# A change to a kernel

A Trainium2 kernel in raw Bass. Each change is traced through the code before it is run; then its result is given, and at the end why.

## The inputs

From the reference program:

~~~python
kernel_name = 'mk_adaln_d2_jaxref_r4_1f09a2'
~~~

The reference program's inputs, by name, type and shape:

~~~text
L0_attn_x: float32 [8, 512, 256]
L0_attn_W_ret: float32 [256, 256]
L0_attn_b_ret: float32 [256]
L0_attn_ln1_scale: float32 [256]
L0_attn_ln1_bias: float32 [256]
L0_attn_W1: float32 [256, 1024]
L0_attn_b1: float32 [1024]
L0_attn_W2: float32 [1024, 256]
L0_attn_b2: float32 [256]
L0_attn_ln2_scale: float32 [256]
L0_attn_ln2_bias: float32 [256]
L0_ffn_gate_w: float32 [256, 8]
L0_ffn_w1: float32 [8, 256, 128]
L0_ffn_b1: float32 [8, 128]
L0_ffn_w2: float32 [8, 128, 256]
L0_ffn_b2: float32 [8, 256]
L0_c: float32 [8, 256]
L0_wmod: float32 [256, 1536]
L1_attn_q_w: float32 [256, 256]
L1_attn_q_b: float32 [256]
L1_attn_k_w: float32 [256, 256]
L1_attn_k_b: float32 [256]
L1_attn_v_w: float32 [256, 256]
L1_attn_v_b: float32 [256]
L1_attn_o_w: float32 [256, 256]
L1_attn_o_b: float32 [256]
L1_attn_qn_scale: float32 [256]
L1_attn_kn_scale: float32 [256]
L1_ffn_sg_w: float32 [512, 256]
L1_ffn_su_w: float32 [512, 256]
L1_ffn_sd_w: float32 [256, 512]
L1_ffn_router_w: float32 [8, 256]
L1_ffn_routing_bias: float32 [8]
L1_ffn_wg: float32 [8, 512, 256]
L1_ffn_wu: float32 [8, 512, 256]
L1_ffn_wd: float32 [8, 256, 512]
L1_c: float32 [8, 256]
L1_wmod: float32 [256, 1536]
~~~

## The kernel

This version passes the check below. Parts that the changes do not touch are left out, as marked.

~~~python
from contextlib import ExitStack
import concourse.bass as bass
from concourse import mybir
F32 = mybir.dt.float32
F32R = mybir.dt.float32r
BF16 = mybir.dt.bfloat16
F16 = mybir.dt.float16
ALU = mybir.AluOpType
ACT = mybir.ActivationFunctionType
AX = mybir.AxisListType.X
P = 128
B, S, D = 8, 512, 256
NT = S // P
KC = D // P
F0 = 1024
MC = F0 // P
E = 8
F1 = 512
IC = F1 // P
H, HD = 16, 16
SA, CA, SB, CB = range(4)
# ... lines 22 to 24 left out
SIG_SCALE = 2.0 ** 14
HEAD, REST = 0, 1
PASSES = ((HEAD, HEAD), (HEAD, REST), (REST, HEAD))
def product(pe, out, terms):
    steps = [(left, right, i, j) for left, right in terms for i, j in PASSES]
    for n, (left, right, i, j) in enumerate(steps):
        last = pe.matmul(out, left(i), right(j), start=n == 0, stop=n == len(steps) - 1)
    return last
class Core:
# ... lines 34 to 36 left out
        self.hT = self.sb("hT", [P, KC, B, S])
        self.logits = self.sb("logits", [P, B, NT, E])
# ... lines 39 to 41 left out
        self.gate = self.sb("gate", [P, B, D])
        self.ident = self.sb("ident", [P, P])
# ... lines 44 to 48 left out
        self.passed = self.sem("passed")
    def sb(self, name, shape, dt=F32, ctx=None):
        return (ctx or self.ctx).enter_context(self.nc.sbuf_tensor(name, shape, dt))
    def sem(self, name):
        sem = self.nc.alloc_semaphore(name)
# ... lines 54 to 169 left out
    def gather(self, tile, tiles=range(NT)):
        for t in tiles:
            last = self.nc.vector.bn_stats(self.stats[:, t, :], tile(t))
        if t == NT - 1:
            last.then_inc(self.stats_done, 1)
    def aggregate(self, dve, b):
        dve.drain()
        for t in range(NT):
            last = self.nc.vector.bn_aggr(self.moments[:, t, :], self.stats[:, t, :])
        last.then_inc(self.moments_done, 1)
    def invert(self, pool, b):
        pool.wait_ge(self.moments_done, b + 1)
        self.nc.gpsimd.tensor_tensor(self.shifted[:], self.moments[:, :, 1], self.eps, ALU.add).then_inc(
            self.shifted_done, 1)
        pool.wait_ge(self.shifted_done, b + 1)
        self.nc.gpsimd.tensor_tensor(self.inv_std[:], self.shifted[:], self.c.neg_half[:, 0:NT], ALU.pow).then_inc(
            self.inv_done, 1)
    def apply(self, dve, b, to, tile, done):
        dve.wait_ge(self.inv_done, b + 1)
        for t in range(NT):
            last = self.nc.vector.tensor_scalar(to[:, t, :], tile(t), self.moments[:, t, 0:1], self.inv_std[:, t:t + 1],
                                                ALU.subtract, ALU.mult)
        last.then_inc(done, 1)
def transposes(pe, c, to, tiles):
    for k in range(KC):
        for t in range(NT):
            last = pe.transpose(to[:, k, t * P:(t + 1) * P], tiles[:, t, k * P:(k + 1) * P], c.ident[:])
    return last
def rows_of(ps, t):
    return ps[:, t // 2, (t % 2) * D:(t % 2 + 1) * D]
def retention_part(c, a, w_ret, w_in, w_out):
    nc = c.nc
    with ExitStack() as ctx:
        def sb(name, shape, dt=F32):
            return c.sb(name, shape, dt, ctx)
# ... lines 205 to 207 left out
        half, eps = sb("half", [P, S]), sb("ln_eps", [P, NT])
# ... lines 209 to 218 left out
        gate_scale, gate_bias, y_scaled = sb("gate_scale", [P, D]), sb("gate_bias", [P, D]), sb("y_scaled", [P, NT, D])
# ... lines 220 to 223 left out
        tables_loaded, tables_set, b_out_head = c.sem("tables_loaded"), c.sem("tables_set"), c.sem("b_out_head")
        xn_done, xT_done, h0_done, h0_split = c.sem("xn_done"), c.sem("xT_done"), c.sem("h0_done"), c.sem("h0_split")
        ret_done, sig_done, average_done = c.sem("ret_done"), c.sem("sig_done"), c.sem("average_done")
        sum_done, sumT_done, n1_done, n1T_done = c.sem("sum_done"), c.sem("sumT_done"), c.sem("n1_done"), c.sem("n1T_done")
        h1_done, h1_split, in_done, g_done = c.sem("h1_done"), c.sem("h1_split"), c.sem("in_done"), c.sem("g_done")
        hidden_split, out_done = c.sem("hidden_split"), c.sem("out_done")
        gate_rows_done, x_biased, scaled_done, x_done = (c.sem("gate_rows_done"), c.sem("x_biased"),
                                                         c.sem("scaled_done"), c.sem("x_done"))
        next_done, nextT_done = c.sem("next_done"), c.sem("nextT_done")
        next_h_done, hT_kept = c.sem("next_h_done"), c.sem("hT_kept")
        logits_done, logits_kept, sums_read = c.sem("logits_done"), c.sem("logits_kept"), c.sem("sums_read")
        COLUMNS = (("b_ret", b_ret), ("ln1_scale", ln1_scale), ("ln1_bias", ln1_bias), ("b_in", b_in))
        ROWS = (("L0_attn_ln2_scale", ln2_scale), ("L0_attn_ln2_bias", ln2_bias))
        N_TABLES = 16 * (len(COLUMNS) + len(ROWS) + 2)
# ... lines 238 to 343 left out
                def next_by_feature(b):
                    pe.wait_ge(next_done, b + 1)
                    transposes(nc.tensor, c, tp_ps, xn_next).then_inc(nextT_done, 1)
                def route(b):
                    pe.wait_ge(next_h_done, b + 1)
                    for t in range(NT):
                        for k in range(KC):
                            last = nc.tensor.matmul(tp_ps[:, 0, t * E:(t + 1) * E], h[:, k, t * P:(t + 1) * P],
                                                    gate_w[:, k, :], start=k == 0, stop=k == KC - 1)
                    last.then_inc(logits_done, 1)
# ... lines 354 to 421 left out
                def iteration(b, first=False, final=False):
                    gelu(b, range(0, 7))
                    if not first:
                        tail(b - 1)
                    gelu(b, range(7, MC))
                    if not final:
                        front(b + 1, first)
# ... lines 429 to 497 left out
                def keep_logits(b):
                    dve.wait_ge(c.start, 1)
                    dve.wait_ge(logits_done, b + 1)
                    nc.vector.tensor_copy(c.logits[:, b], tp_ps[:, 0, 0:NT * E].rearrange("p (t e) -> p t e", t=NT)
                                          ).then_inc(logits_kept, 1)
# ... lines 503 to 553 left out
        scaled, heads_done, rests_done = c.sem(name + "_scaled"), c.sem(name + "_heads"), c.sem(name + "_rests")
# ... lines 555 to 602 left out
        logits, coef = c.logits[:].rearrange("p b t e -> p (b t) e"), c.coef[:].rearrange("p b t e -> p (b t) e")
# ... lines 604 to 631 left out
        def sb(name, shape, dt=F32):
            return c.sb("e0_" + name, shape, dt, ctx)
        b_up, b_down, ones, eps = sb("b_up", [P, E]), sb("b_down", [E, D]), sb("ones", [P, 1]), sb("eps", [P, NT])
        norm = Norm(c, ctx, "e0_norm", eps[:])
        h_parts, coef = sb("h_parts", [P, 2, KC, S], F32R), sb("coef", [P, NT, E])
        coefT, acc, y = sb("coefT", [E, S]), sb("acc", [P, NT, D]), sb("y", [P, NT, D])
# ... lines 638 to 762 left out
def attention_part(c, a, w_qk, w_v, w_o):
    nc = c.nc
    PAIRS = H // 2
    VW = 3 * HD + 1
    with ExitStack() as ctx:
        def sb(name, shape, dt=F32):
            return c.sb("at_" + name, shape, dt, ctx)
        qk_bias, v_bias, o_bias = sb("qk_bias", [P, 2 * D]), sb("v_bias", [P, D]), sb("o_bias", [P, D])
        cos, sin, router_w = sb("cos", [P, NT, HD]), sb("sin", [P, NT, HD]), sb("router_w", [P, KC, E])
        eps, rms_eps = sb("eps", [P, NT]), sb("rms_eps", [P, B * NT])
        norm = Norm(c, ctx, "at_norm", eps[:])
        mean_square, inv_rms = sb("mean_square", [P, B * NT]), sb("inv_rms", [P, B, NT])
        h_parts = sb("h_parts", [P, 2, KC, S], F32R)
# ... lines 776 to 787 stand in the diff
        (tables_loaded, tables_set, ms_done, inv_rms_done, head_done, h_split, qk_done, v_done, qk_scaled, v_kept,
         cos_done, rot_done, sin_done, qk_head_done, qk_split, qkT_done, qkT_kept, v1_done, v_split, score_done, sig_done, sig_head_done,
         sig_split, av_done, sum_done, inv_done, heads_done, oT_done, o_head_done, o_split, proj_done, gated,
# ... lines 791 to 796 left out
        N_TABLES = 16 * 6
        def by_head(t):
            return wide[:, t % 2, :].rearrange("p (i h c d) -> p i h c d", i=2, h=H, c=4)
        def heads_of(v):
            return v.rearrange("p (h d) -> p h d", d=HD)
        with nc.Block() as block:
            @block.sync
            def _(sp):
                for name, to, n in (("qk_bias", qk_bias, 2 * D), ("L1_attn_v_b", v_bias, D), ("L1_attn_o_b", o_bias, D)):
                    sp.dma_start(to[:], a[name].unsqueeze(0).broadcast_to([P, n])).then_inc(tables_loaded, 16)
                sp.dma_start(cos[:], a["cos"]).then_inc(tables_loaded, 16)
                sp.dma_start(sin[:], a["sin"]).then_inc(tables_loaded, 16)
                sp.dma_start(router_w[:], a["router_w"].rearrange("(k p) e -> p k e", p=P)).then_inc(tables_loaded, 16)
# ... lines 810 to 815 stand in the diff
                nc.gpsimd.tensor_tensor(inv_rms[:].rearrange("p b t -> p (b t)"), mean_square[:], c.neg_half[:],
                                        ALU.pow).then_inc(inv_rms_done, 1)
# ... lines 818 to 878 stand in the diff
                        for k in (2 * j, 2 * j + 1):
                            last = nc.tensor.matmul(sc_ps[:, k, :], qkT[base:base + 64, 1, pair, k * P:(k + 1) * P],
# ... lines 881 to 887 stand in the diff
                        at = (n % 2) * 256 + t * 64
                        for k in range(NT):
                            for part in (sig_head, sig_rest):
                                last = nc.tensor.matmul(o_ps[:, (n // 2) % 2, at:at + VW],
                                                        part[:, n % 2, k, t * P:(t + 1) * P], v_parts[:, k, n, :],
# ... lines 893 to 977 stand in the diff
                    nc.vector.scalar_tensor_tensor(out=qk[:, buf, :], in0=a_ps[:, buf, :],
                                                   scalar=inv_rms[:, b, t:t + 1], in1=qk_bias[:], op0=ALU.mult,
                                                   op1=ALU.add).then_inc(qk_scaled, 1)
                    dve.wait_ge(qk_scaled, NT * b + t + 1)
                    src = qk[:, buf, :].rearrange("p (h d two) -> p h d two", two=2, d=HD // 2)
                    to = turned[:, buf, :].rearrange("p (h d two) -> p h d two", two=2, d=HD // 2)
                    sines = sin[:, t, :].rearrange("p (d two) -> p d two", two=2)
                    for i in range(2):
                        last = nc.vector.tensor_tensor(to[:, :, :, i], src[:, :, :, 1 - i],
# ... lines 987 to 999 stand in the diff
                    src = rotated[:, t % 2, :].rearrange("p (i h d) -> p i h d", i=2, d=HD)
                    to, of = by_head(t).bitcast(F32R), by_head(t)
                    nc.vector.tensor_tensor(to[:, 0, :, 1:4:2, :], src[:, 0].unsqueeze(2).broadcast_to([P, H, 2, HD]),
# ... lines 1003 to 1008 stand in the diff
                    buf = pair % 2
                    nc.vector.tensor_reduce(o_sum[:, buf].rearrange("p n t d -> p (n t) d"),
                                            got[:, :, 0:3 * HD].rearrange("p n (c d) -> p n d c", c=3), AX, ALU.add)
                    nc.vector.tensor_scalar(denom[:, buf, :], got[:, :, 3 * HD], SUM_EPS * SIG_SCALE, None,
                                            ALU.add).then_inc(sum_done, 1)
                    dve.wait_ge(sum_done, PAIRS * b + pair + 1)
                    nc.vector.reciprocal(inv_denom[:, buf, :], denom[:, buf, :]).then_inc(inv_done, 1)
                    dve.wait_ge(inv_done, PAIRS * b + pair + 1)
                    to = rows[:, :, 2 * pair * HD:(2 * pair + 2) * HD].rearrange("p t (n d) -> p n t d", n=2)
                    for n in range(2):
                        last = nc.vector.tensor_tensor(to[:, n], o_sum[:, buf, n],
# ... lines 1020 to 1070 stand in the diff
    with ExitStack() as ctx:
        weight_sum, inv_sum = c.sb("route_weight_sum", [P, N], ctx=ctx), c.sb("route_inv_sum", [P, N], ctx=ctx)
        biased, probs, count, chosen = (c.sb("route_" + n, [P, N, E], ctx=ctx)
# ... lines 1074 to 1076 left out
        logits, coef = c.logits[:].rearrange("p b t e -> p (b t) e"), c.coef[:].rearrange("p b t e -> p (b t) e")
# ... lines 1078 to 1097 left out
def silu_experts_part(c, a, out):
    nc = c.nc
    NX = E + 1
    CHUNK = (2 * KC * F1 + IC * D) // B
    with ExitStack() as ctx:
        def sb(name, shape, dt=F32):
            return c.sb("e1_" + name, shape, dt, ctx)
        raw, w = sb("raw", [P, B, CHUNK]), sb("w", [P, 2, 2, B, CHUNK], F32R)
        h_parts, hidden = sb("h_parts", [P, 2, KC, S], F32R), sb("hidden", [P, 2, IC, S], F32R)
        silu, gu = sb("silu", [P, 2, S]), sb("gu", [P, 2, S])
        acc, coef = sb("acc", [P, B, NT, D]), sb("coef", [P, NX * B, NT])
# ... lines 1109 to 1124 left out
        with nc.Block() as block:
# ... lines 1126 to 1137 left out
            def _(pe):
                def step(n, buf, chunks):
                    pe.wait_ge(w_split, chunks)
                    pe.wait_ge(h_split, n + 1)
                    for i in range(IC):
                        if i >= 2:
                            pe.wait_ge(gu_done, IC * n + i - 1)
                        for which, ps, done in ((0, gate_ps, gate_done), (1, up_ps, up_done)):
# ... lines 1146 to 1152 stand in the diff
                            for m, (p, r) in enumerate(PASSES):
                                last = nc.tensor.matmul(down_ps[:, t, 0:D], hidden[:, p, i, t * P:(t + 1) * P],
                                                        down_rows(buf, r, i), start=i == 0 and m == 0,
                                                        stop=i == IC - 1 and m == 2)
                    last.then_inc(down_done, 1)
# ... lines 1158 to 1164 left out
            def _(act):
                def split_weight_heads(b, buf):
                    nc.scalar.activation(w[:, buf, HEAD, b], raw[:, b], ACT.Copy).then_inc(w_head_done, 1)
                def head_of_h(b):
                    nc.scalar.activation(h_parts[:, HEAD], c.hT[:, :, b, :], ACT.Copy).then_inc(h_head_done, 1)
                def step(n, b, buf, after, more_weights):
                    def silu_of(i):
# ... lines 1172 to 1178 stand in the diff
                        act.wait_ge(gu_done, IC * n + i + 1)
                        nc.scalar.activation(hidden[:, HEAD, i, :], gu[:, i % 2, :], ACT.Copy).then_inc(hidden_head_done, 1)
                    if after is not None:
                        act.wait_ge(up_done, IC * (n + 1))
# ... lines 1183 to 1199 left out
            def _(dve):
                def split_weight_rests(m, b, buf):
                    dve.wait_ge(w_head_done, m + 1)
                    nc.vector.tensor_tensor(w[:, buf, REST, b], raw[:, b], w[:, buf, HEAD, b].bitcast(F32),
                                            ALU.subtract).then_inc(w_split, 1)
                def rest_of_h(n, b):
                    dve.wait_ge(h_head_done, n + 1)
                    nc.vector.tensor_tensor(h_parts[:, REST], c.hT[:, :, b, :], h_parts[:, HEAD].bitcast(F32),
# ... lines 1208 to 1214 stand in the diff
                                                ALU.mult).then_inc(gu_done, 1)
                    times_up(0)
                    for i in range(IC):
# ... lines 1218 to 1226 left out
                    dve.wait_ge(down_done, n + 1)
                    for t in range(NT):
                        last = nc.vector.scalar_tensor_tensor(out=acc[:, b, t, :], in0=down_ps[:, t, 0:D],
                                                              scalar=coef[:, n, t:t + 1], in1=acc[:, b, t, :],
# ... lines 1231 to 1242 stand in the diff
                dve.drain()
                for b in range(B):
                    split_weight_rests(b, b, 0)
# ... lines 1246 to 1276 left out
            w_qk = c.sb("w_qk", [P, 2, KC, 2 * D], F32R, weights)
            w_v = c.sb("w_v", [P, 2, KC, D], F32R, weights)
# ... lines 1279 to 1307 left out
    for gate, up, down in [tuple(i["L1_ffn_" + n] for n in ("sg_w", "su_w", "sd_w"))] + [
            tuple(i["L1_ffn_" + n][e] for n in ("wg", "wu", "wd")) for e in range(E)]:
# ... lines 1310 to 1332 left out
~~~

## The check

Each version is built for the chip and then run in the instruction-level simulator with its race detector on. The run must end, and the outputs must be finite and agree with the reference within bounds. A version can fail by a data race, a semaphore race, a deadlock, NaN or inf, wrong values, a read of memory that it has not written, or a refusal by the build. The simulator fills memory that was never written with NaN and refuses most reads of bytes that still belong to an earlier tile. The race detector takes semaphore waits and drains, with what follows from them, as order. Queue order serves between TensorE's matmuls and transposes, except in the row-tile case below; on another engine it does not order a compute instruction's write after an earlier compute instruction's read, whatever the distance. It also counts as data races, when nothing orders them, two engines on one PSUM bank and 32-partition quadrant, reads included; two matmuls from different row tiles of one tiling mode into one bank and quadrant; and two Pool instructions in which different Q7 cores both read or both write the same 16 partitions, the cores being counted from each operand's start partition. A wait on an engine's compute instruction covers its earlier compute instructions. Most reads of SBUF or PSUM bytes last written under another tensor's name are refused, padding included.

## Change 1, to the kernel above

~~~diff
--- before.py
+++ after.py
@@ -776,12 +776,17 @@
         qk, turned, rotated = sb("qk", [P, 2, 2 * D]), sb("turned", [P, 2, 2 * D]), sb("rotated", [P, 2, 2 * D])
         wide = sb("wide", [P, 2, 4 * S])
         qkT = sb("qkT", [P, 2, PAIRS, S], F32R)
-        v, v_left = sb("v", [P, NT, D]), sb("v_left", [P, NT, D])
+        v = sb("v", [P, NT, D])
         v_parts = sb("v_parts", [P, NT, H, VW], BF16)
-        sig_head, sig_rest = sb("sig_head", [P, 2, NT, S], F16), sb("sig_rest", [P, 2, NT, S], F16)
+        sig_head_mem, sig_rest_mem = sb("sig_head", [P, 2 * NT * D]), sb("sig_rest", [P, 2 * NT * D])
+        sig_head = sig_head_mem[:].bitcast(F16).rearrange("p (u t s) -> p u t s", u=2, t=NT)
+        sig_rest = sig_rest_mem[:].bitcast(F16).rearrange("p (u t s) -> p u t s", u=2, t=NT)
+        v_left = sig_head_mem[:, 0:NT * D].rearrange("p (t d) -> p t d", t=NT)
+        gated_rows = sig_rest_mem[:, 0:NT * D].rearrange("p (t d) -> p t d", t=NT)
+        h = sig_rest_mem[:, NT * D:].rearrange("p (k s) -> p k s", k=KC)
         o_sum, denom, inv_denom = sb("o_sum", [P, 2, 2, NT, HD]), sb("denom", [P, 2, 2 * NT]), sb("inv_denom", [P, 2, 2 * NT])
+        o_parts = sb("o_parts", [P, 2, KC, S], F32R)
         rows, gate_bias = sb("rows", [P, NT, D]), sb("gate_bias", [P, D])
-        h = qk[:].rearrange("p k s -> p k s")
         a_ps = c.psum("at_a_ps", 2, ctx)
         sc_ps = c.psum("at_sc_ps", 4, ctx)
         o_ps = c.psum("at_o_ps", 2, ctx)
@@ -810,6 +815,65 @@
                 sp.dma_start(c.gate[:], c.gates_dram[1, 0].unsqueeze(0).broadcast_to([P, B, D])).then_inc(c.constants, 16)
             @block.gpsimd
             def _(pool):
+                vh = v[:].rearrange("p t (h d) -> p (t h) d", d=HD)
+                left = v_left.rearrange("p t (h d) -> p (t h) d", d=HD)
+                v_sources = (vh, left, left)
+                def v_part(part):
+                    return v_parts[:, :, :, part * HD:(part + 1) * HD].rearrange("p t h d -> p (t h) d")
+                def bias_x(b):
+                    nc.gpsimd.tensor_tensor(gate_bias[:], c.gate[:, b, :], o_bias[:], ALU.mult).then_inc(gb_done, 1)
+                    pool.wait_ge(c.start, 1)
+                    pool.wait_ge(gb_done, b + 1)
+                    nc.gpsimd.tensor_tensor(c.x[:, b], c.x[:, b], gate_bias[:].unsqueeze(1).broadcast_to([P, NT, D]),
+                                            ALU.add).then_inc(x_biased, 1)
+                def times_cos(b, t):
+                    pool.wait_ge(qk_scaled, NT * b + t + 1)
+                    nc.gpsimd.tensor_tensor(heads_of(rotated[:, t % 2, :]), heads_of(qk[:, t % 2, :]),
+                                            cos[:, t, :].unsqueeze(1).broadcast_to([P, 2 * H, HD]),
+                                            ALU.mult).then_inc(cos_done, 1)
+                def keep_v_part(b, part):
+                    if part == 0:
+                        pool.wait_ge(v_kept, 2 * (b + 1))
+                        if not (isinstance(b, int) and b == 0):
+                            pool.wait_ge(av_done, H * b)
+                    else:
+                        pool.wait_ge(v1_done, 2 * b + part)
+                    pool.sem_inc(c.passed, 1)
+                    nc.gpsimd.tensor_copy(v_part(part), v_sources[part]).then_inc(v_split, 1)
+                def left_of_v(b, part):
+                    pool.wait_ge(v_split, 3 * b + part + 1)
+                    nc.gpsimd.tensor_tensor(left, v_sources[part], v_part(part), ALU.subtract).then_inc(v1_done, 1)
+                def sigmoid_heads(b, n):
+                    for j in range(2):
+                        if j == 0 and n == 0:
+                            pool.wait_ge(v_split, 3 * (b + 1))
+                        if j == 0 and n >= 2:
+                            pool.wait_ge(av_done, H * b + n - 1)
+                        pool.wait_ge(sig_done, 2 * (H * b + n) + j + 1)
+                        pool.sem_inc(c.passed, 1)
+                        nc.gpsimd.tensor_scalar(sig_head[:, n % 2, 2 * j:2 * j + 2].rearrange("p t s -> p (t s)"),
+                                                wide[:, n % 2, 2 * j * S:(2 * j + 2) * S],
+                                                SIG_SCALE, 1.0, ALU.mult, ALU.mult).then_inc(sig_head_done, 1)
+                def iteration(b, after):
+                    for n in range(H):
+                        sigmoid_heads(b, n)
+                        if n == 0:
+                            bias_x(b)
+                        if after is not None and n in (10, 11):
+                            times_cos(after, n - 10)
+                    if after is not None:
+                        keep_v_part(after, 0)
+                        left_of_v(after, 0)
+                        times_cos(after, 2)
+                        keep_v_part(after, 1)
+                        times_cos(after, 3)
+                        left_of_v(after, 1)
+                    norm.invert(pool, b)
+                    if after is not None:
+                        keep_v_part(after, 2)
+                    pool.wait_ge(c.start, 1)
+                    pool.wait_ge(next_done, b + 1)
+                    nc.gpsimd.tensor_copy(c.hT[:, :, b, :], h).then_inc(hT_kept, 1)
                 pool.memset(eps[:], LN_EPS)
                 pool.memset(v_parts[:, :, :, VW - 1], 1.0).then_inc(tables_set, 1)
                 pool.wait_ge(ms_done, 1)
@@ -818,61 +882,46 @@
                 pool.wait_ge(tables_loaded, N_TABLES)
                 pool.wait_ge(c.constants, 48)
                 pool.wait_ge(tables_set, 1)
-                with pool.Fori(0, B) as b:
-                    nc.gpsimd.tensor_tensor(gate_bias[:], c.gate[:, b, :], o_bias[:], ALU.mult).then_inc(gb_done, 1)
-                    pool.wait_ge(c.start, 1)
-                    pool.wait_ge(gb_done, b + 1)
-                    nc.gpsimd.tensor_tensor(c.x[:, b], c.x[:, b], gate_bias[:].unsqueeze(1).broadcast_to([P, NT, D]),
-                                            ALU.add).then_inc(x_biased, 1)
-                    for t in range(NT):
-                        pool.wait_ge(qk_scaled, NT * b + t + 1)
-                        nc.gpsimd.tensor_tensor(heads_of(rotated[:, t % 2, :]), heads_of(qk[:, t % 2, :]),
-                                                cos[:, t, :].unsqueeze(1).broadcast_to([P, 2 * H, HD]),
-                                                ALU.mult).then_inc(cos_done, 1)
-                    pool.wait_ge(v_kept, 2 * (b + 1))
-                    pool.sem_inc(c.passed, 1)
-                    vh = v[:].rearrange("p t (h d) -> p (t h) d", d=HD)
-                    left = v_left[:].rearrange("p t (h d) -> p (t h) d", d=HD)
-                    for part, src in ((0, vh), (1, left), (2, left)):
-                        to = v_parts[:, :, :, part * HD:(part + 1) * HD].rearrange("p t h d -> p (t h) d")
-                        nc.gpsimd.tensor_copy(to, src).then_inc(v_split, 1)
-                        if part < 2:
-                            pool.wait_ge(v_split, 3 * b + part + 1)
-                            nc.gpsimd.tensor_tensor(left, src, to, ALU.subtract).then_inc(v1_done, 1)
-                            pool.wait_ge(v1_done, 2 * b + part + 1)
-                            pool.sem_inc(c.passed, 1)
-                    for n in range(H):
-                        if n >= 2:
-                            pool.wait_ge(av_done, H * b + n - 1)
-                        pool.wait_ge(sig_done, 2 * (H * b + n + 1))
-                        pool.sem_inc(c.passed, 1)
-                        nc.gpsimd.tensor_scalar(sig_head[:, n % 2].rearrange("p t s -> p (t s)"), wide[:, n % 2, :],
-                                                SIG_SCALE, 1.0, ALU.mult, ALU.mult).then_inc(sig_head_done, 1)
-                    norm.invert(pool, b)
-                    pool.wait_ge(c.start, 1)
-                    pool.wait_ge(next_done, b + 1)
-                    nc.gpsimd.tensor_copy(c.hT[:, :, b, :], h).then_inc(hT_kept, 1)
+                for t in range(NT):
+                    times_cos(0, t)
+                for part in range(3):
+                    keep_v_part(0, part)
+                    if part < 2:
+                        left_of_v(0, part)
+                with pool.Fori(0, B - 1) as b:
+                    iteration(b, b + 1)
+                iteration(B - 1, None)
             @block.tensor
             def _(pe):
-                def project(t):
-                    cols = slice(t * P, (t + 1) * P)
-                    product(nc.tensor, a_ps[:, t % 2, :],
-                            [(lambda i, k=k: h_parts[:, i, k, cols], lambda j, k=k: w_qk[:, j, k, :])
-                             for k in range(KC)]).then_inc(qk_done, 1)
-                    last = product(nc.tensor, rows_of(o_ps, t),
-                                   [(lambda i, k=k: h_parts[:, i, k, cols], lambda j, k=k: w_v[:, j, k, :])
+                def values(b, t):
+                    if t == 0:
+                        pe.wait_ge(h_split, b + 1)
+                    last = product(nc.tensor, rows_of(a_ps, t),
+                                   [(lambda i, k=k: h_parts[:, i, k, t * P:(t + 1) * P], lambda j, k=k: w_v[:, j, k, :])
                                     for k in range(KC)])
                     if t % 2:
                         last.then_inc(v_done, 1)
-                def by_feature(t):
-                    for i in range(2):
-                        for pair in range(PAIRS):
-                            n = i * PAIRS + pair
-                            last = nc.tensor.transpose(sc_ps[:, n // 4, (n % 4) * P:(n % 4 + 1) * P],
-                                                       wide[:, t % 2, n * P:(n + 1) * P], c.ident[:])
-                    last.then_inc(qkT_done, 1)
+                def queries_keys(b, t):
+                    if t < 2:
+                        pe.wait_ge(v_kept, 2 * b + t + 1)
+                    product(nc.tensor, a_ps[:, t % 2, :],
+                            [(lambda i, k=k: h_parts[:, i, k, t * P:(t + 1) * P], lambda j, k=k: w_qk[:, j, k, :])
+                             for k in range(KC)]).then_inc(qk_done, 1)
+                def by_feature(b, t, i):
+                    if i == 1:
+                        pe.wait_ge(qk_split, NT * b + t + 1)
+                        if t:
+                            pe.wait_ge(qkT_kept, NT * b + t)
+                    for pair in range(PAIRS):
+                        n = i * PAIRS + pair
+                        last = nc.tensor.transpose(sc_ps[:, n // 4, (n % 4) * P:(n % 4 + 1) * P],
+                                                   wide[:, t % 2, n * P:(n + 1) * P], c.ident[:])
+                    if i == 0:
+                        last.then_inc(qkT_done, 1)
                 def scores(b, n):
                     base, pair = 64 * (n % 2), n // 2
+                    if n == 0:
+                        pe.wait_ge(qkT_kept, NT * (b + 1))
                     for j in range(2):
                         if n >= 1:
                             pe.wait_ge(sig_done, 2 * (H * b + n) + j - 1)
@@ -881,7 +930,9 @@
                                                     qkT[base:base + 64, 0, pair, :], start=True, stop=True)
                         last.then_inc(score_done, 1)
                 def attend(b, n):
-                    pe.wait_ge(sig_split, H * b + n + 1)
+                    if n == 0:
+                        pe.wait_ge(v_split, 3 * (b + 1))
+                    pe.wait_ge(sig_split, 2 * (H * b + n + 1))
                     if n % 2 == 0 and n >= 4:
                         pe.wait_ge(heads_done, PAIRS * b + n // 2 - 1)
                     for t in range(NT):
@@ -893,85 +944,154 @@
                                                         start=k == 0 and part is sig_head,
                                                         stop=k == NT - 1 and part is sig_rest)
                     last.then_inc(av_done, 1)
-                pe.wait_ge(tables_loaded, N_TABLES)
-                pe.wait_ge(tables_set, 1)
-                with pe.Fori(0, B) as b:
-                    pe.wait_ge(h_split, b + 1)
-                    project(0)
-                    project(1)
+                def output_by_feature(b):
+                    pe.wait_ge(heads_done, PAIRS * (b + 1))
+                    transposes(nc.tensor, c, sc_ps, rows).then_inc(oT_done, 1)
+                def project(b):
                     for t in range(NT):
-                        pe.wait_ge(qk_split, NT * b + t + 1)
-                        if t:
-                            pe.wait_ge(qkT_kept, NT * b + t)
-                        by_feature(t)
-                        if t < 2:
-                            if t == 0:
-                                pe.wait_ge(v_kept, 2 * b + 1)
-                            project(t + 2)
-                    pe.wait_ge(qkT_kept, NT * (b + 1))
-                    scores(b, 0)
-                    for n in range(H):
-                        if n + 1 < H:
-                            scores(b, n + 1)
-                        if n == 0:
-                            pe.wait_ge(v_split, 3 * (b + 1))
-                        attend(b, n)
-                    pe.wait_ge(heads_done, PAIRS * (b + 1))
-                    transposes(nc.tensor, c, a_ps, rows).then_inc(oT_done, 1)
-                    pe.wait_ge(o_split, b + 1)
-                    for t in range(NT):
-                        last = product(nc.tensor, rows_of(sc_ps, t),
-                                       [(lambda i, k=k: h_parts[:, i, k, t * P:(t + 1) * P],
+                        last = product(nc.tensor, rows_of(o_ps, t),
+                                       [(lambda i, k=k: o_parts[:, i, k, t * P:(t + 1) * P],
                                          lambda j, k=k: w_o[:, j, k, :]) for k in range(KC)])
                     last.then_inc(proj_done, 1)
+                def next_by_feature(b):
                     pe.wait_ge(xn_done, b + 1)
-                    transposes(nc.tensor, c, a_ps, rows).then_inc(xT_done, 1)
+                    transposes(nc.tensor, c, o_ps, rows).then_inc(xT_done, 1)
+                def route(b):
                     pe.wait_ge(next_done, b + 1)
                     for t in range(NT):
                         for k in range(KC):
                             last = nc.tensor.matmul(o_ps[:, 0, t * E:(t + 1) * E], h[:, k, t * P:(t + 1) * P],
                                                     router_w[:, k, :], start=k == 0, stop=k == KC - 1)
                     last.then_inc(logits_done, 1)
+                def early(b, n):
+                    if 2 <= n < 6:
+                        values(b, n - 2)
+                    elif n in (7, 8):
+                        queries_keys(b, n - 7)
+                def iteration(b, after):
+                    for n in range(H):
+                        if n + 2 < H:
+                            scores(b, n + 2)
+                        attend(b, n)
+                        if after is not None:
+                            early(after, n)
+                    if after is None:
+                        output_by_feature(b)
+                        pe.wait_ge(o_split, b + 1)
+                        project(b)
+                        next_by_feature(b)
+                        route(b)
+                        return
+                    by_feature(after, 0, 1)
+                    output_by_feature(b)
+                    queries_keys(after, 2)
+                    pe.wait_ge(o_split, b + 1)
+                    by_feature(after, 0, 0)
+                    project(b)
+                    by_feature(after, 1, 1)
+                    by_feature(after, 1, 0)
+                    queries_keys(after, 3)
+                    for t in (2, 3):
+                        by_feature(after, t, 1)
+                        by_feature(after, t, 0)
+                    next_by_feature(b)
+                    scores(after, 0)
+                    route(b)
+                    scores(after, 1)
+                    pe.wait_ge(logits_kept, b + 1)
+                pe.wait_ge(tables_loaded, N_TABLES)
+                pe.wait_ge(tables_set, 1)
+                for t in range(NT):
+                    values(0, t)
+                for t in range(NT):
+                    if t >= 2:
+                        by_feature(0, t - 2, 1)
+                        by_feature(0, t - 2, 0)
+                    queries_keys(0, t)
+                for t in (2, 3):
+                    by_feature(0, t, 1)
+                    by_feature(0, t, 0)
+                scores(0, 0)
+                scores(0, 1)
+                with pe.Fori(0, B - 1) as b:
+                    iteration(b, b + 1)
+                iteration(B - 1, None)
             @block.scalar
             def _(act):
-                with act.Fori(0, B) as b:
+                def head_of_h(b):
+                    if not (isinstance(b, int) and b == 0):
+                        act.wait_ge(c.start, 1)
+                        act.wait_ge(qk_done, NT * b)
                     nc.scalar.activation(h_parts[:, HEAD], c.hT[:, :, b, :], ACT.Copy).then_inc(head_done, 1)
-                    for t in range(NT):
-                        act.wait_ge(rot_done, NT * b + t + 1)
-                        if t >= 2:
-                            act.wait_ge(qkT_done, NT * b + t - 1)
-                        src = rotated[:, t % 2, :].rearrange("p (i h d) -> p i h d", i=2, d=HD)
-                        to = by_head(t).bitcast(F32R)
-                        nc.scalar.activation(to[:, 0, :, 0:3:2, :], src[:, 0].unsqueeze(2).broadcast_to([P, H, 2, HD]),
-                                             ACT.Copy)
-                        nc.scalar.activation(to[:, 1, :, 0:2, :], src[:, 1].unsqueeze(2).broadcast_to([P, H, 2, HD]),
-                                             ACT.Copy).then_inc(qk_head_done, 1)
-                        act.wait_ge(qkT_done, NT * b + t + 1)
-                        for n in range(4):
-                            last = nc.scalar.activation(
-                                qkT[:, n // 2, (n % 2) * 4:(n % 2) * 4 + 4, t * P:(t + 1) * P],
-                                sc_ps[:, n, :].rearrange("p (g s) -> p g s", g=4), ACT.Copy)
-                        last.then_inc(qkT_kept, 1)
-                    for n in range(H):
+                def queries_keys_heads(b, t):
+                    act.wait_ge(rot_done, NT * b + t + 1)
+                    if t >= 2:
+                        act.wait_ge(qkT_done, NT * b + t - 1)
+                    elif not (isinstance(b, int) and b == 0):
+                        act.wait_ge(sig_split, 2 * (H * b - 1 + t))
+                    src = rotated[:, t % 2, :].rearrange("p (i h d) -> p i h d", i=2, d=HD)
+                    to = by_head(t).bitcast(F32R)
+                    nc.scalar.activation(to[:, 0, :, 0:3:2, :], src[:, 0].unsqueeze(2).broadcast_to([P, H, 2, HD]),
+                                         ACT.Copy)
+                    nc.scalar.activation(to[:, 1, :, 0:2, :], src[:, 1].unsqueeze(2).broadcast_to([P, H, 2, HD]),
+                                         ACT.Copy).then_inc(qk_head_done, 1)
+                def keep_by_feature(b, t):
+                    act.wait_ge(qkT_done, NT * b + t + 1)
+                    for n in range(4):
+                        last = nc.scalar.activation(
+                            qkT[:, n // 2, (n % 2) * 4:(n % 2) * 4 + 4, t * P:(t + 1) * P],
+                            sc_ps[:, n, :].rearrange("p (g s) -> p g s", g=4), ACT.Copy)
+                    last.then_inc(qkT_kept, 1)
+                def sigmoids(b, n):
+                    for j in range(2):
                         if n >= 2:
-                            act.wait_ge(sig_split, H * b + n - 1)
-                        for j in range(2):
-                            act.wait_ge(score_done, 2 * (H * b + n) + j + 1)
-                            nc.scalar.activation(wide[:, n % 2, j * 2 * S:(j + 1) * 2 * S],
-                                                 sc_ps[:, 2 * j:2 * j + 2, :].rearrange("p n s -> p (n s)"),
-                                                 ACT.Sigmoid, scale=float(HD) ** -0.5).then_inc(sig_done, 1)
+                            act.wait_ge(sig_split, 2 * (H * b + n - 2) + j + 1)
+                        act.wait_ge(score_done, 2 * (H * b + n) + j + 1)
+                        nc.scalar.activation(wide[:, n % 2, j * 2 * S:(j + 1) * 2 * S],
+                                             sc_ps[:, 2 * j:2 * j + 2, :].rearrange("p n s -> p (n s)"),
+                                             ACT.Sigmoid, scale=float(HD) ** -0.5).then_inc(sig_done, 1)
+                def output_head(b):
                     act.wait_ge(oT_done, b + 1)
-                    nc.scalar.activation(h_parts[:, HEAD], a_ps[:], ACT.Copy).then_inc(o_head_done, 1)
+                    nc.scalar.activation(o_parts[:, HEAD], sc_ps[:, 0:KC, :], ACT.Copy).then_inc(o_head_done, 1)
+                def modulate(b):
                     act.wait_ge(c.start, 1)
                     act.wait_ge(xT_done, b + 1)
                     for k in range(KC):
-                        last = nc.scalar.activation(h[:, k, :], a_ps[:, k, :], ACT.Identity,
+                        last = nc.scalar.activation(h[:, k, :], o_ps[:, k, :], ACT.Identity,
                                                     bias=c.mod[:, 1, SB, k, bass.ds(b, 1)],
                                                     scale=c.mod[:, 1, CB, k, bass.ds(b, 1)])
                     last.then_inc(next_done, 1)
+                def iteration(b, after):
+                    for n in range(H):
+                        sigmoids(b, n)
+                        if after is not None and n == 1:
+                            head_of_h(after)
+                    if after is not None:
+                        queries_keys_heads(after, 0)
+                    output_head(b)
+                    if after is not None:
+                        queries_keys_heads(after, 1)
+                        keep_by_feature(after, 0)
+                        queries_keys_heads(after, 2)
+                        keep_by_feature(after, 1)
+                        queries_keys_heads(after, 3)
+                        keep_by_feature(after, 2)
+                        keep_by_feature(after, 3)
+                    modulate(b)
+                head_of_h(0)
+                for t in range(NT):
+                    queries_keys_heads(0, t)
+                    keep_by_feature(0, t)
+                with act.Fori(0, B - 1) as b:
+                    iteration(b, b + 1)
+                iteration(B - 1, None)
             @block.vector
             def _(dve):
-                def scale_and_turn(b, t):
+                def rest_of_h(b):
+                    dve.wait_ge(head_done, b + 1)
+                    nc.vector.tensor_tensor(h_parts[:, REST], c.hT[:, :, b, :], h_parts[:, HEAD].bitcast(F32),
+                                            ALU.subtract).then_inc(h_split, 1)
+                def rotate(b, t):
                     dve.wait_ge(c.start, 1)
                     dve.wait_ge(qk_done, NT * b + t + 1)
                     buf = t % 2
@@ -987,13 +1107,15 @@
                                                        sines[:, :, i].unsqueeze(1).broadcast_to([P, 2 * H, HD // 2]),
                                                        ALU.mult)
                     last.then_inc(sin_done, 1)
+                def add_turned(b, t):
+                    buf = t % 2
                     dve.wait_ge(sin_done, NT * b + t + 1)
                     dve.wait_ge(cos_done, NT * b + t + 1)
                     nc.vector.tensor_tensor(rotated[:, buf, :], rotated[:, buf, :], turned[:, buf, :],
                                             ALU.add).then_inc(rot_done, 1)
                 def keep_values(b, half):
                     dve.wait_ge(v_done, 2 * b + half + 1)
-                    nc.vector.tensor_tensor(v[:, 2 * half:2 * half + 2, :], o_ps[:, half, :].rearrange("p (t d) -> p t d", t=2),
+                    nc.vector.tensor_tensor(v[:, 2 * half:2 * half + 2, :], a_ps[:, half, :].rearrange("p (t d) -> p t d", t=2),
                                             v_bias[:].unsqueeze(1).broadcast_to([P, 2, D]), ALU.add).then_inc(v_kept, 1)
                 def rests(b, t):
                     dve.wait_ge(qk_head_done, NT * b + t + 1)
@@ -1003,6 +1125,13 @@
                                             of[:, 0, :, 0:3:2, :], ALU.subtract)
                     nc.vector.tensor_tensor(to[:, 1, :, 2:4, :], src[:, 1].unsqueeze(2).broadcast_to([P, H, 2, HD]),
                                             of[:, 1, :, 0:2, :], ALU.subtract).then_inc(qk_split, 1)
+                def sigmoid_rests(b, n):
+                    for j in range(2):
+                        dve.wait_ge(sig_head_done, 2 * (H * b + n) + j + 1)
+                        nc.vector.scalar_tensor_tensor(out=sig_rest[:, n % 2, 2 * j:2 * j + 2].rearrange("p t s -> p (t s)"),
+                                                       in0=wide[:, n % 2, 2 * j * S:(2 * j + 2) * S], scalar=SIG_SCALE,
+                                                       in1=sig_head[:, n % 2, 2 * j:2 * j + 2].rearrange("p t s -> p (t s)"),
+                                                       op0=ALU.mult, op1=ALU.subtract).then_inc(sig_split, 1)
                 def sum_parts(b, pair):
                     dve.wait_ge(av_done, H * b + 2 * pair + 2)
                     got = o_ps[:, pair % 2, :].rearrange("p (n w) -> p n w", w=64)
@@ -1020,51 +1149,83 @@
                                                        inv_denom[:, buf, n * NT:(n + 1) * NT].unsqueeze(2).broadcast_to(
                                                            [P, NT, HD]), ALU.mult)
                     last.then_inc(heads_done, 1)
+                def output_rest(b):
+                    dve.wait_ge(o_head_done, b + 1)
+                    nc.vector.tensor_tensor(o_parts[:, REST], sc_ps[:, 0:KC, :], o_parts[:, HEAD].bitcast(F32),
+                                            ALU.subtract).then_inc(o_split, 1)
+                def update_x(b):
+                    dve.wait_ge(proj_done, b + 1)
+                    nc.vector.tensor_tensor(gated_rows, o_ps[:].rearrange("p n (t d) -> p (n t) d", d=D),
+                                            c.gate[:, b, :].unsqueeze(1).broadcast_to([P, NT, D]),
+                                            ALU.mult).then_inc(gated, 1)
+                    dve.wait_ge(c.start, 1)
+                    dve.wait_ge(gated, b + 1)
+                    dve.wait_ge(x_biased, b + 1)
+                    nc.vector.tensor_tensor(c.x[:, b], c.x[:, b], gated_rows, ALU.add).then_inc(x_done, 1)
+                    dve.wait_ge(c.start, 1)
+                    dve.wait_ge(x_done, b + 1)
+                    norm.gather(lambda t: c.x[:, b, t, :])
+                    norm.aggregate(dve, b)
+                def normalise(b):
+                    norm.apply(dve, b, rows, lambda t: c.x[:, b, t, :], xn_done)
+                def keep_logits(b):
+                    dve.wait_ge(c.start, 1)
+                    dve.wait_ge(logits_done, b + 1)
+                    nc.vector.tensor_copy(c.logits[:, b], o_ps[:, 0, 0:NT * E].rearrange("p (t e) -> p t e", t=NT)
+                                          ).then_inc(logits_kept, 1)
+                def early(b, n):
+                    if n == 1:
+                        rest_of_h(b)
+                    elif n in (4, 6):
+                        keep_values(b, (n - 4) // 2)
+                    elif n in (9, 10):
+                        rotate(b, n - 9)
+                    elif n in (12, 13):
+                        add_turned(b, n - 12)
+                def iteration(b, after):
+                    for n in range(H):
+                        sigmoid_rests(b, n)
+                        if n % 2 == 1 and n >= 3:
+                            sum_parts(b, n // 2 - 1)
+                        if after is not None:
+                            early(after, n)
+                    if after is not None:
+                        rests(after, 0)
+                    sum_parts(b, PAIRS - 1)
+                    if after is None:
+                        output_rest(b)
+                        update_x(b)
+                        normalise(b)
+                        keep_logits(b)
+                        dve.wait_ge(hT_kept, b + 1)
+                        return
+                    output_rest(b)
+                    rests(after, 1)
+                    rotate(after, 2)
+                    add_turned(after, 2)
+                    update_x(b)
+                    rests(after, 2)
+                    rotate(after, 3)
+                    add_turned(after, 3)
+                    normalise(b)
+                    rests(after, 3)
+                    keep_logits(b)
+                    dve.wait_ge(hT_kept, b + 1)
                 nc.vector.tensor_scalar(mean_square[:], c.square_sum[:].rearrange("p b t -> p (b t)"), 1.0 / D, RMS_EPS,
                                         ALU.mult, ALU.add).then_inc(ms_done, 1)
                 dve.wait_ge(inv_rms_done, 1)
                 dve.wait_ge(tables_loaded, N_TABLES)
                 dve.wait_ge(c.constants, 48)
-                with dve.Fori(0, B) as b:
-                    dve.wait_ge(head_done, b + 1)
-                    nc.vector.tensor_tensor(h_parts[:, REST], c.hT[:, :, b, :], h_parts[:, HEAD].bitcast(F32),
-                                            ALU.subtract).then_inc(h_split, 1)
-                    for t in range(NT):
-                        scale_and_turn(b, t)
-                        if t % 2:
-                            keep_values(b, t // 2)
-                        rests(b, t)
-                    for n in range(H):
-                        dve.wait_ge(sig_head_done, H * b + n + 1)
-                        nc.vector.scalar_tensor_tensor(out=sig_rest[:, n % 2].rearrange("p t s -> p (t s)"),
-                                                       in0=wide[:, n % 2, :], scalar=SIG_SCALE,
-                                                       in1=sig_head[:, n % 2].rearrange("p t s -> p (t s)"),
-                                                       op0=ALU.mult, op1=ALU.subtract).then_inc(sig_split, 1)
-                        if n % 2 == 1 and n >= 3:
-                            sum_parts(b, n // 2 - 1)
-                    sum_parts(b, PAIRS - 1)
-                    dve.wait_ge(o_head_done, b + 1)
-                    nc.vector.tensor_tensor(h_parts[:, REST], a_ps[:], h_parts[:, HEAD].bitcast(F32),
-                                            ALU.subtract).then_inc(o_split, 1)
-                    dve.wait_ge(proj_done, b + 1)
-                    gated_rows = v
-                    nc.vector.tensor_tensor(gated_rows[:], sc_ps[:, 0:2, :].rearrange("p n (t d) -> p (n t) d", d=D),
-                                            c.gate[:, b, :].unsqueeze(1).broadcast_to([P, NT, D]),
-                                            ALU.mult).then_inc(gated, 1)
-                    dve.wait_ge(c.start, 1)
-                    dve.wait_ge(gated, b + 1)
-                    dve.wait_ge(x_biased, b + 1)
-                    nc.vector.tensor_tensor(c.x[:, b], c.x[:, b], gated_rows[:], ALU.add).then_inc(x_done, 1)
-                    dve.wait_ge(c.start, 1)
-                    dve.wait_ge(x_done, b + 1)
-                    norm.gather(lambda t: c.x[:, b, t, :])
-                    norm.aggregate(dve, b)
-                    norm.apply(dve, b, rows, lambda t: c.x[:, b, t, :], xn_done)
-                    dve.wait_ge(c.start, 1)
-                    dve.wait_ge(logits_done, b + 1)
-                    nc.vector.tensor_copy(c.logits[:, b], o_ps[:, 0, 0:NT * E].rearrange("p (t e) -> p t e", t=NT)
-                                          ).then_inc(logits_kept, 1)
-                    dve.wait_ge(hT_kept, b + 1)
+                rest_of_h(0)
+                keep_values(0, 0)
+                keep_values(0, 1)
+                for t in range(NT):
+                    rotate(0, t)
+                    add_turned(0, t)
+                    rests(0, t)
+                with dve.Fori(0, B - 1) as b:
+                    iteration(b, b + 1)
+                iteration(B - 1, None)
 def sigmoid_router(c, a):
     nc = c.nc
     N = B * NT
@@ -1146,7 +1307,7 @@
                             product(nc.tensor, ps[:, i % 2, :],
                                     [(lambda p, k=k: gate_up(buf, p, k, which, i),
                                       lambda p, k=k: h_parts[:, p, k, :]) for k in range(KC)]).then_inc(done, 1)
-                    pe.wait_ge(acc_done, n)
+                    pe.wait_ge(acc_done, n + 1)
                     for i in range(IC):
                         pe.wait_ge(hidden_split, IC * n + i + 1)
                         for t in range(NT):
@@ -1172,7 +1333,7 @@
                         act.wait_ge(gate_done, IC * n + i + 1)
                         nc.scalar.activation(silu[:, i % 2, :], gate_ps[:, i % 2, :], ACT.Silu).then_inc(silu_done, 1)
                     silu_of(0)
-                    act.wait_ge(down_done, n)
+                    act.wait_ge(acc_done, n + 1)
                     for i in range(IC):
                         if i + 1 < IC:
                             silu_of(i + 1)
@@ -1208,7 +1369,10 @@
                                             ALU.subtract).then_inc(h_split, 1)
                 def step(n, b, buf, after, more_weights):
                     def times_up(i):
-                        dve.wait_ge(hidden_split, IC * n + max(i - 1, 0))
+                        if i < 2:
+                            dve.wait_ge(acc_done, n + 1)
+                        else:
+                            dve.wait_ge(hidden_split, IC * n + i - 1)
                         dve.wait_ge(silu_done, IC * n + i + 1)
                         dve.wait_ge(up_done, IC * n + i + 1)
                         nc.vector.tensor_tensor(gu[:, i % 2, :], silu[:, i % 2, :], up_ps[:, i % 2, :],
@@ -1231,12 +1395,12 @@
                                                               op0=ALU.mult, op1=ALU.add)
                     last.then_inc(acc_done, 1)
                 def finish(b):
-                    dve.wait_ge(acc_done, b + E * B + 1)
+                    dve.wait_ge(acc_done, b + E * B + 2)
                     nc.vector.tensor_tensor(acc[:, b], acc[:, b], c.gate[:, b, :].unsqueeze(1).broadcast_to([P, NT, D]),
                                             ALU.mult).then_inc(y_done, 1)
                     dve.wait_ge(y_done, b + 1)
                     nc.vector.tensor_tensor(c.x[:, b], c.x[:, b], acc[:, b], ALU.add).then_inc(x_done, 1)
-                nc.vector.memset(acc[:], 0.0)
+                nc.vector.memset(acc[:], 0.0).then_inc(acc_done, 1)
                 nc.vector.memset(coef[:, 0:B, :], 1.0)
                 nc.vector.tensor_copy(coef[:, B:, :].rearrange("p (e b) t -> p (b t) e", e=E),
                                       c.coef[:].rearrange("p b t e -> p (b t) e"))
~~~

### Trace

1. Hunks in order.
- Allocations: `sig_head_mem`, `sig_rest_mem` become F32 [128, 2048] with F16 views; `v_left` aliases words 0:1024 of `sig_head_mem` (slot 0); `gated_rows` words 0:1024 and `h` words 1024:2048 of `sig_rest_mem` (slots 0, 1); new `o_parts`.
- Pool: helpers; batch 0 prologue, `Fori(0, 7)`, tail; `sig_head_done` twice per head.
- PE: V goes to `a_ps`, output transposes to `sc_ps`, projection and next transposes to `o_ps`; batch b+1 interleaved.
- ACT, DVE: same reordering; `sig_split` twice per head.
- Experts: `acc_done` gains one increment from the memset; waits shifted by 1 or replaced.

2. Space. `v_left` (4 KiB) goes, `o_parts` (2·2·512·4 = 8 KiB) comes: net 4 KiB. The total cannot be formed from the printed lines. PSUM stays 2+4+2 = 8 banks. All aliases are views of one tensor name.

3. Prologue deadlock? PE: `values` 0..3 (needs `h_split` 1), `queries_keys(0,0)` needs `v_kept` 1, `(0,1)` needs 2; DVE gives both before `rotate(0,0)`. `by_feature(0,0,1)` needs `qk_split` 1, from `rests(0,0)` after `qk_head_done` 1, `rot_done` 1, `cos_done` 1, which Pool gives first. ACT `queries_keys_heads(0,2)` needs `qkT_done` 1; PE issues `queries_keys(0,2)` after `by_feature(0,0,·)`. Every wait is met.

4. `a_ps` reuse. `values(1,0)` writes `a_ps` after `h_split` 2; `rest_of_h(1)` follows `rotate(0,3)`, whose `dve.wait_ge(qk_scaled, ...)` covers the last reads. `queries_keys(after,2)` follows `by_feature(after,0,1)` with `qk_split` NT·after+1, later on DVE than `rotate(after,0)`. `queries_keys(after,3)` follows `qk_split` +2. Bank 0 read by `keep_values(after,0)` needs `v_done` 2b+1 while PE writes bank 1 only. Ordered.

5. Steady loop deadlock, b=0. PE `scores(0,n+2)` waits `sig_done` 2(n+2)+j-1, that is sigmoids(n+1, j); those wait `sig_split` of head n-1, which needs Pool `sigmoid_heads(n-1)`, which needs `av_done` n-2, already issued. Pool `times_cos(1,0)` after n=10 needs DVE `rotate(1,0)` after n=9, needing PE `queries_keys(1,0)` after attend 7. No cycle. Tail: Pool `keep_v_part(1,0)` needs `av_done` 16; `times_cos(1,2)` needs `rotate(1,2)`, which follows `output_rest` and `rests(1,1)`; ACT's `queries_keys_heads(1,1)` precedes `keep_by_feature(1,0)`. `norm.invert` follows `times_cos(1,3)`, `normalise` follows `add_turned(1,3)`. PE `by_feature(1,3,1)` needs `rests(1,3)`, after `normalise`, with ACT `queries_keys_heads(1,3)` needing `qkT_done` 6 from PE earlier. `route` needs `modulate`, after `keep_by_feature(1,3)`. All satisfiable, also for b=6 and the final b=7.

6. `sc_ps` in the tail. `by_feature(after,0,1)` writes banks 2,3; `attend(b,15)` waited `sig_split` 32(b+1), so all sigmoids are read. `output_by_feature` writes banks 0,1; `output_head` then `output_rest` read them in turn via `o_head_done`. `by_feature(after,0,0)` overwrites banks 0,1 after `pe.wait_ge(o_split, b + 1)`. Later t wait `qkT_kept`. `scores(after,0)` waits `qkT_kept` NT(after+1); `scores(after,1)` waits `sig_done` per half. Closed.

7. `o_ps`. `project` follows `heads_done` 8(b+1). `next_by_feature` waits `xn_done`, after `update_x` read it. `route` waits `next_done`. `attend(after,0)` follows `pe.wait_ge(logits_kept, b + 1)`. Bank 1 was last read by `modulate`, covered by `next_done`.

8. `wide`. `queries_keys_heads(after,0)` waits `sig_split` 2(16·after-1): head 14 fully split, slot 0; t=1 waits 32·after, head 15. Pool reads precede through `sig_head_done`. `sigmoids(after,0)` writes after `score_done`, behind all transposes. With n≥2 the wait 2(Hb+n-2)+j+1 matches half j. Correct.

9. Alias `v_left` on `sig_head` slot 0. `left_of_v(after,0)` follows `av_done` H·after, so attend 14 and, through `sig_split`, DVE's reads are done. `sigmoid_heads(after,0)` waits `v_split` 3(after+1), covering the last read of `left`. `left_of_v(.,1)` is in place after `v_split`. Closed.

10. Alias `gated_rows`, `h` on `sig_rest`. `update_x` writes after `proj_done`, behind attend 14. `sigmoid_rests(after,0)` writes later than `dve.wait_ge(x_done, b + 1)`. `modulate` writes `h` after `xT_done`, behind attend 15. `sigmoid_rests(after,1)` overwrites `h` after `logits_done` (route) and `dve.wait_ge(hT_kept, b + 1)` (Pool copy). Both readers are covered.

11. Same-engine write after read on DVE: `turned`. `rotate(after,2)` writes `turned[:,0]`, read by `add_turned(after,0)`; `rests(after,0)` waited `qk_head_done`, which follows `rot_done`. `rotate(after,3)`: `rests(after,1)` likewise. Write to `qk[:,0]` in `rotate(after,2)` against Pool's `times_cos(after,0)`: `add_turned(after,0)` waited `cos_done`; DVE's own read of `qk` is covered by `sin_done`. In `rotate(after,0)` for the new batch the previous `add_turned(b,2)` and `rests` cover it.

12. `rotated`. `times_cos(after,2)` writes slot 0 after `qk_scaled` NT·after+3, issued after `rests(after,0)` (a wait covers earlier DVE instructions), which followed ACT's read. `times_cos(after,3)`: `rests(after,1)` precedes `rotate(after,3)`. `times_cos(after,0)`: `rests(b,2)` earlier. `queries_keys_heads(after,2)` waits `qkT_done` +1 for `wide`. Safe.

13. `h_parts`, `v`, `o_parts`. `head_of_h(after)` waits `qk_done` NT·after; the last DVE read of HEAD precedes `h_split`, waited by PE. `keep_values(after,0)` writes `v`, last read by `left_of_v(b,0)`; DVE waited `sig_head_done` of batch b, later on Pool. `output_head(b)` overwrites `o_parts` after `oT_done`, later on PE than `project(b-1)`. `c.hT[:, :, after]` is read before the Pool copy into that batch, through the long chain to `next_done`.

14. `gate_bias`, `c.x`, norm. `bias_x(b)` writes `gate_bias`, read by Pool's add in batch b-1. Pool waited `moments_done` b, after DVE waited `x_biased` b: ordered. `rows`: `sum_parts(after,0)` follows `av_done`, behind `next_by_feature`; `normalise` follows `proj_done`. `shifted` and `inv_std` reuse runs through `moments_done` and `next_done`.

15. Semaphore values. `sig_head_done`, `sig_split` reach 2·16·8 = 256, equal to what `sig_done` reaches in the unchanged count. Each has one incrementing engine, in order. `acc_done` is incremented only on DVE.

16. Experts. After step n-1 `acc_done` is n+1. PE and ACT wait n+1: n=0 is met by the memset. ACT's wait implies `down_done` n, which it replaces. `times_up(0)`, `(1)` wait n+1, covering all of step n-1's DVE reads of `gu`, and also ordering the memset before the first accumulate; ACT reads precede through `hidden_head_done`, whose DVE wait lies in lines left out. `finish(b)`: step 64+b yields 66+b = b+E·B+2, matching.

17. Legality. Pool operands are SBUF only; `output_rest` and `update_x` take one PSUM input each; F16 views sit on 4-byte boundaries. `H * b` with `after = b + 1` is an ordinary loop expression.

18. No fault was found on the printed lines. The riskiest new access is `sigmoid_rests(after,1)` overwriting `h`, closed by `dve.wait_ge(hT_kept, b + 1)` and the `logits_done` wait. Residual risk lies in SBUF space and unprinted expert waits. The version is expected to pass.

Verdict before the run: it passes the check (chance of passing: 66 in 100).

### Result

The version passed the check.

## Why change 1 passed

A near version failed with a data race:

~~~text
RaceCondition: Single-core race (core 0)
WRITE(at_sig_head) without proper synchronization with prior op READ(at_sig_head) which is Pool instruction #150, but this WRITE is only synchronized with Pool instructions through #149.
Prior Instruction I-2454 :  PL TensorCopy out=[dt.bfloat16@at_v_parts_set+32:[[3136, 128], [49, 64], [1, 16]]] in=[dt.float32@at_sig_head_set:[[2048, 128], [1, 1024]]]  update:S[at_v_split]++1
[cut]
~~~

From that version to this one:

~~~diff
--- before.py
+++ after.py
@@ -846,4 +846,6 @@
                 def sigmoid_heads(b, n):
                     for j in range(2):
+                        if j == 0 and n == 0:
+                            pool.wait_ge(v_split, 3 * (b + 1))
                         if j == 0 and n >= 2:
                             pool.wait_ge(av_done, H * b + n - 1)
@@ -858,6 +860,6 @@
                         if n == 0:
                             bias_x(b)
-                        if after is not None and n in (13, 14):
-                            times_cos(after, n - 13)
+                        if after is not None and n in (10, 11):
+                            times_cos(after, n - 10)
                     if after is not None:
                         keep_v_part(after, 0)
@@ -965,6 +967,6 @@
                     if 2 <= n < 6:
                         values(b, n - 2)
-                    elif n in (9, 11):
-                        queries_keys(b, (n - 9) // 2)
+                    elif n in (7, 8):
+                        queries_keys(b, n - 7)
                 def iteration(b, after):
                     for n in range(H):
@@ -1177,8 +1179,8 @@
                     elif n in (4, 6):
                         keep_values(b, (n - 4) // 2)
-                    elif n in (11, 13):
-                        rotate(b, (n - 11) // 2)
-                    elif n in (14, 15):
-                        add_turned(b, n - 14)
+                    elif n in (9, 10):
+                        rotate(b, n - 9)
+                    elif n in (12, 13):
+                        add_turned(b, n - 12)
                 def iteration(b, after):
                     for n in range(H):
~~~

The weak place is the new alias: `v_left = sig_head_mem[:, 0:NT * D]` occupies words 0:1024, the bytes of `sig_head[:, 0]`. Before the change `v_left` was its own tensor. Pool reads it last in `keep_v_part(b, 2)`, and Pool's `sigmoid_heads(b, 0)` then overwrites it. The wait on `sig_done` gives no order: `scores` waits only on `qkT_kept` for n = 0, and PE's `v_split` wait stands in `attend`, which comes later. The order comes from `pool.wait_ge(v_split, 3 * (b + 1))`, met by the third copy of batch b.

The near version lacked this wait. In its message the reader I-2454 copies 1024 words of `at_sig_head` to `at_v_parts_set+32`, that is part 2 (2·HD = 32). The writer is not printed; it is likely the `tensor_scalar` of `sigmoid_heads`. The covered #149 is likely `left_of_v(b, 1)`, waited on through `v1_done`.

The deciding rule is the check's, seen in the message: on Pool, queue order does not order a write after an earlier read. The Trainium skill, "GPSIMD Engine Reference", says consecutive Pool instructions are no barrier between Q7 cores, but describes reads of another core's writes. Here each core keeps its own 16 partitions, so the check is stricter than that page. Behaviour on the chip: not run.

The trace in hindsight. Step 9 decided the case: it named the alias and closed it with the `v_split` wait at 3(after+1). Step 18 ranked the overwrite of `h` as riskiest, while the near version's run points to `v_left`. Step 2 left the SBUF total open after a net 4 KiB growth; the build accepted it. Step 16 rested on left-out lines for the DVE wait on `hidden_head_done` and for the order of expert steps behind 66+b. Step 17 guessed that `H * b` with `after = b + 1` builds. The pass settles these doubts for the build and the simulator only.

To carry over. When a change lays one buffer over another, find the old view's last reader and the new view's first writer, and look for a wait or an explicit drain, with what follows from them, that covers the reader, such as a wait on the reader's own semaphore count. This holds also when both sit on the Pool queue, where the race detector takes no order from the queue.
